# A change to a kernel

A Trainium2 kernel in Tile for eight cores. Each change is traced through the code before it is run; then its result is given, and at the end why.

## The inputs

From the reference program:

~~~python
kernel_name = 'mk_adaln_d1_jaxref_r8_846b46'
_drawn_inputs = setup_float32
def setup_float32(seed: int=0):
    np.random.seed(seed)
    _w = jnp.asarray
    def _L0_attn_setup():
        import jax, jax.numpy as jnp
        import numpy as np
        N_FILTERS = 128
        N_HEADS = 16
        key = jax.random.key(0)
        k1, k2, k3 = jax.random.split(key, 3)
        x = jax.random.normal(k1, (8, 128, N_FILTERS), dtype=jnp.float32)
        w_qkv = jax.random.normal(k2, (N_FILTERS, N_FILTERS * 3), dtype=jnp.float32) * (0.02 / N_FILTERS) ** 0.5
        w_out = jax.random.normal(k3, (N_FILTERS, N_FILTERS), dtype=jnp.float32) * (0.02 / N_FILTERS) ** 0.5
        return {'x': x, 'w_qkv': w_qkv, 'w_out': w_out}
    _L0_attn_in = _L0_attn_setup()
    def _L0_ffn_setup():
        import jax, jax.numpy as jnp
        import numpy as np
        TOP_K = 2
        EPS = 1e-20
        def _moe(x, w_router, w_gate, w_up, w_down):
            B, S, D = x.shape
            E = w_router.shape[1]
            xf = x.reshape(-1, D)
            T = xf.shape[0]
            scores = jax.nn.softmax(xf @ w_router, axis=-1)
            topk_w, topk_idx = jax.lax.top_k(scores, TOP_K)
            topk_w = topk_w / (jnp.sum(topk_w, axis=-1, keepdims=True) + EPS)
            comb = jnp.zeros((T, E), dtype=xf.dtype).at[jnp.arange(T)[:, None], topk_idx].set(topk_w)
            g = jnp.einsum('td,edh->eth', xf, w_gate)
            u = jnp.einsum('td,edh->eth', xf, w_up)
            h = jax.nn.silu(g) * u
            out_e = jnp.einsum('eth,ehd->etd', h, w_down)
            y = jnp.einsum('etd,te->td', out_e, comb)
            return y.reshape(B, S, D)
        key = jax.random.key(0)
        ks = jax.random.split(key, 5)
        B, S, D, E, H = (2, 256, 128, 8, 176)
        sd = 1.0 / np.sqrt(D)
        sh = 1.0 / np.sqrt(H)
        return {'x': jax.random.normal(ks[0], (B, S, D), dtype=jnp.float32), 'w_router': jax.random.normal(ks[1], (D, E), dtype=jnp.float32) * sd, 'w_gate': jax.random.normal(ks[2], (E, D, H), dtype=jnp.float32) * sd, 'w_up': jax.random.normal(ks[3], (E, D, H), dtype=jnp.float32) * sd, 'w_down': jax.random.normal(ks[4], (E, H, D), dtype=jnp.float32) * sh}
    _L0_ffn_in = _L0_ffn_setup()
    _L0_c = _w((lambda *s: np.random.randn(*s).astype(np.float32) * 0.05)(8, 128))
    _L0_wmod = _w((lambda *s: np.random.randn(*s).astype(np.float32) * 0.05)(128, 6 * 128) * 128 ** (-0.5))
    _d = {'L0_attn_x': _L0_attn_in['x'], 'L0_attn_w_qkv': _L0_attn_in['w_qkv'], 'L0_attn_w_out': _L0_attn_in['w_out'], 'L0_ffn_w_router': _L0_ffn_in['w_router'], 'L0_ffn_w_gate': _L0_ffn_in['w_gate'], 'L0_ffn_w_up': _L0_ffn_in['w_up'], 'L0_ffn_w_down': _L0_ffn_in['w_down'], 'L0_c': _L0_c, 'L0_wmod': _L0_wmod}
    _x0 = _d['L0_attn_x']
    _d['L0_attn_x'] = jax.random.normal(jax.random.fold_in(jax.random.key(0), 1), (8, 512, 128), dtype=_x0.dtype)
    del _x0
    return _d
def setup_float32(seed=0):
    import zlib
    import numpy as np
    out = dict(_drawn_inputs(seed))
    spreads = {}
    factors = {'L0_attn_w_qkv': 22.25, 'L0_attn_w_out': 22.821}
    for name, (base, spread) in spreads.items():
        noise = np.random.default_rng([zlib.crc32(name.encode()), seed]).standard_normal(out[name].shape)
        drawn = base * np.exp(spread * noise) if base else spread * noise
        out[name] = jnp.asarray(drawn.astype(out[name].dtype))
    for name, factor in factors.items():
        out[name] = (out[name] * factor).astype(out[name].dtype)
    return out
def setup_inputs():
    return {k: jnp.asarray(v).astype(jnp.bfloat16) for k, v in setup_float32(0).items()}
~~~

## The kernel

This version passes the check below.

~~~python
from contextlib import ExitStack
import concourse.bass as bass
from concourse import mybir
F32 = mybir.dt.float32
BF16 = mybir.dt.bfloat16
ACT = mybir.ActivationFunctionType
OP = mybir.AluOpType
PSUM = bass.MemoryType.PSUM
N = 512
D = 128
H = 16
E = 8
HID = 176
NJ = E * HID // 128
EPS = 1e-5
SCALE = 128.0 ** -0.5
def input_shard_spec():
    mesh = ("core_a", "core_b", "hbm")
    return {"L0_attn_x": (mesh, None, None), "L0_c": (mesh, None)}
def pieces():
    out = []
    for j in range(NJ):
        lo, hi = j * 128, (j + 1) * 128
        for e in range(lo // HID, (hi - 1) // HID + 1):
            a, b = max(lo, e * HID), min(hi, (e + 1) * HID)
            out.append((j, e, a - lo, b - lo, a - e * HID, b - e * HID))
    return out
def kernel(tc, ins, outs):
    nc = tc.nc
    x_d, c_d = ins["L0_attn_x"], ins["L0_c"]
    out = outs[0]
    with ExitStack() as st:
        cp = st.enter_context(tc.tile_pool(name="const", bufs=1))
        wk = st.enter_context(tc.tile_pool(name="work", bufs=2))
        pp = st.enter_context(tc.tile_pool(name="probs", bufs=3))
        ps_s = st.enter_context(tc.tile_pool(name="ps_s", bufs=2, space=PSUM))
        ps_av = st.enter_context(tc.tile_pool(name="ps_av", bufs=1, space=PSUM))
        ps_m = st.enter_context(tc.tile_pool(name="ps_m", bufs=3, space=PSUM))
        xs = cp.tile([128, 4, D], BF16, name="xs")
        nc.sync.dma_start(out=xs[:], in_=x_d[0].rearrange("(j p) d -> p j d", p=128))
        cT = cp.tile([128, 1], BF16, name="cT")
        nc.scalar.dma_start(out=cT[:], in_=c_d[:, :].rearrange("o k -> k o"))
        wmod = cp.tile([128, 6 * D], BF16, name="wmod")
        nc.scalar.dma_start(out=wmod[:], in_=ins["L0_wmod"][:, :])
        wqkv = cp.tile([128, 3 * D], BF16, name="wqkv")
        nc.sync.dma_start(out=wqkv[:], in_=ins["L0_attn_w_qkv"][:, :])
        wo = cp.tile([128, D], BF16, name="wo")
        nc.sync.dma_start(out=wo[:], in_=ins["L0_attn_w_out"][:, :])
        wr = cp.tile([128, E], BF16, name="wr")
        nc.sync.dma_start(out=wr[:], in_=ins["L0_ffn_w_router"][:, :])
        wg = cp.tile([128, E, HID], BF16, name="wg")
        nc.sync.dma_start(out=wg[:], in_=ins["L0_ffn_w_gate"].rearrange("e d h -> d e h"))
        wu = cp.tile([128, E, HID], BF16, name="wu")
        nc.sync.dma_start(out=wu[:], in_=ins["L0_ffn_w_up"].rearrange("e d h -> d e h"))
        wd = cp.tile([128, NJ, D], BF16, name="wd")
        nc.sync.dma_start(
            out=wd[:],
            in_=ins["L0_ffn_w_down"].rearrange("e h d -> (e h) d").rearrange("(j p) d -> p j d", p=128),
        )
        ident = cp.tile([128, 128], BF16, name="ident")
        nc.gpsimd.memset(ident[:], 1.0)
        nc.gpsimd.affine_select(out=ident[:], in_=ident[:], pattern=[[-1, 128]], compare_op=OP.is_equal,
                                fill=0.0, base=0, channel_multiplier=1)
        mask = cp.tile([128, 8], F32, name="mask")
        nc.gpsimd.memset(mask[:], 1.0)
        nc.gpsimd.affine_select(out=mask[:], in_=mask[:], pattern=[[-8, 8]], compare_op=OP.is_ge,
                                fill=0.0, base=0, channel_multiplier=1)
        nc.gpsimd.affine_select(out=mask[:], in_=mask[:], pattern=[[8, 8]], compare_op=OP.is_ge,
                                fill=0.0, base=7, channel_multiplier=-1)
        ind = cp.tile([128, 8], F32, name="ind")
        nc.gpsimd.memset(ind[:], 1.0)
        nc.gpsimd.affine_select(out=ind[:], in_=ind[:], pattern=[[-1, 8]], compare_op=OP.is_equal,
                                fill=0.0, base=-64, channel_multiplier=1)
        nhalf = cp.tile([128, 4], F32, name="nhalf")
        nc.gpsimd.memset(nhalf[:], -0.5)
        epst = cp.tile([128, 1], F32, name="epst")
        nc.gpsimd.memset(epst[:], EPS)
        P = pieces()
        wuz = cp.tile([128, len(P), 128], BF16, name="wuz")
        nc.gpsimd.memset(wuz[:], 0.0)
        vt = cp.tile([128, 4, H, 9], BF16, name="vt")
        nc.gpsimd.memset(vt[:], 1.0)
        qT = cp.tile([128, 2, N], BF16, name="qT")
        nc.gpsimd.memset(qT[:], 0.0)
        kT = cp.tile([128, 2, N], BF16, name="kT")
        nc.gpsimd.memset(kT[:], 0.0)
        tc_ = cp.tile([128, 1], F32, name="tc_")
        nc.scalar.activation(out=tc_[:], in_=cT[:], func=ACT.Tanh, scale=0.5)
        ch = cp.tile([128, 1], F32, name="ch")
        nc.gpsimd.tensor_scalar(out=ch[:], in0=cT[:], scalar1=0.5, scalar2=None, op0=OP.mult)
        s1 = cp.tile([128, 128], BF16, name="s1")
        nc.scalar.activation(out=s1[:], in_=tc_[:].to_broadcast([128, 128]), func=ACT.Identity, scale=ch[:], bias=ch[:])
        pmod = ps_m.tile([128, 512], F32, tag="m", name="pmod")
        for j in range(6):
            nc.tensor.matmul(pmod[:, j:j + 1], lhsT=wmod[:, j * D:(j + 1) * D], rhs=s1[:, 0:1], start=True, stop=True)
        for i, j in enumerate((2, 5)):
            nc.tensor.matmul(pmod[:, 128 * (i + 1):128 * (i + 2)], lhsT=s1[:], rhs=wmod[:, j * D:(j + 1) * D],
                             start=True, stop=True)
        st1 = cp.tile([128, 4, 6], F32, name="st1")
        mv1 = cp.tile([128, 4, 2], F32, name="mv1")
        for t in range(4):
            nc.vector.bn_stats(out=st1[:, t, :], in_=xs[:, t, :])
        for t in range(4):
            nc.vector.bn_aggr(out=mv1[:, t, :], in_=st1[:, t, :])
        sd1 = cp.tile([128, 4], F32, name="sd1")
        nc.scalar.activation(out=sd1[:], in_=mv1[:, :, 1], func=ACT.Sqrt, bias=epst[:], scale=1.0)
        modT = cp.tile([128, 6], F32, name="modT")
        nc.vector.tensor_copy(out=modT[:], in_=pmod[:, 0:6])
        m1 = cp.tile([128, 6], F32, name="m1")
        nc.vector.tensor_scalar(out=m1[:], in0=modT[:], scalar1=1.0, scalar2=None, op0=OP.add)
        rs1 = cp.tile([128, 4], F32, name="rs1")
        nc.vector.reciprocal(out=rs1[:], in_=sd1[:])
        xn = cp.tile([128, 4, D], BF16, name="xn1")
        ptr = ps_m.tile([128, 512], BF16, tag="m", name="ptr")
        for t in range(4):
            nc.vector.tensor_scalar(out=xn[:, t, :], in0=xs[:, t, :], scalar1=mv1[:, t, 0:1], scalar2=rs1[:, t:t + 1],
                                    op0=OP.subtract, op1=OP.mult)
            nc.tensor.transpose(ptr[:, t * 128:(t + 1) * 128], xn[:, t, :], ident[:])
        hT = cp.tile([128, N], BF16, name="hT")
        nc.vector.tensor_scalar(out=hT[:, 0:256], in0=ptr[:, 0:256], scalar1=m1[:, 1:2], scalar2=modT[:, 0:1],
                                op0=OP.mult, op1=OP.add)
        nc.scalar.activation(out=hT[:, 256:512], in_=ptr[:, 256:512], func=ACT.Identity, scale=m1[:, 1:2],
                             bias=modT[:, 0:1])
        pq = ps_s.tile([128, 1024], F32, tag="s", name="pq")
        pk = ps_s.tile([128, 1024], F32, tag="s", name="pk")
        for hf in range(2):
            nc.tensor.matmul(pk[0:64, hf * 512:(hf + 1) * 512], lhsT=wqkv[:, D + hf * 64:D + (hf + 1) * 64], rhs=hT[:],
                             start=True, stop=True)
            nc.tensor.matmul(pq[0:64, hf * 512:(hf + 1) * 512], lhsT=wqkv[:, hf * 64:(hf + 1) * 64], rhs=hT[:],
                             start=True, stop=True)
        pv = ps_m.tile([128, 512], F32, tag="m", name="pv")
        for t in range(4):
            nc.tensor.matmul(pv[:, t * 128:(t + 1) * 128], lhsT=hT[:, t * 128:(t + 1) * 128], rhs=wqkv[:, 2 * D:3 * D],
                             start=True, stop=True)
        km = cp.tile([128, H, N], BF16, name="km")
        def mask_k(eng, h):
            eng.tensor_scalar(out=km[:, h, :], in0=kT[:, h // 8, :], scalar1=mask[:, h % 8:h % 8 + 1],
                              scalar2=ind[:, h % 8:h % 8 + 1], op0=OP.mult, op1=OP.add)
        nc.vector.tensor_copy(out=kT[0:64, 0, :], in_=pk[0:64, 0:512])
        nc.scalar.copy(out=qT[0:64, 0, :], in_=pq[0:64, 0:512])
        mask_k(nc.vector, 0)
        mask_k(nc.vector, 1)
        nc.scalar.copy(out=qT[0:64, 1, :], in_=pq[0:64, 512:1024])
        nc.vector.tensor_copy(out=kT[0:64, 1, :], in_=pk[0:64, 512:1024])
        mask_k(nc.vector, 2)
        mask_k(nc.gpsimd, 3)
        nc.vector.tensor_copy(out=vt[:, :, :, 0:8], in_=pv[:].rearrange("p (t h e) -> p t h e", t=4, h=H))
        for h in range(4, H):
            mask_k(nc.vector if h % 2 else nc.gpsimd, h)
        gab = cp.tile([128, 256], F32, name="gab")
        sgn = cp.tile([128, 256], F32, name="sgn")
        nc.vector.tensor_scalar(out=sgn[:], in0=pmod[:, 128:384], scalar1=0.0, scalar2=2.0, op0=OP.is_ge, op1=OP.mult)
        nc.vector.tensor_scalar(out=gab[:], in0=pmod[:, 128:384], scalar1=-1.0, scalar2=None, op0=OP.mult)
        nc.vector.scalar_tensor_tensor(out=gab[:], in0=gab[:], scalar=0.25, in1=pmod[:, 128:384], op0=OP.max, op1=OP.max)
        nc.vector.scalar_tensor_tensor(out=gab[:], in0=sgn[:], scalar=-1.0, in1=gab[:], op0=OP.add, op1=OP.mult)
        wog = cp.tile([128, D], BF16, name="wog")
        nc.gpsimd.tensor_tensor(out=wog[:], in0=wo[:], in1=gab[:, 0:128], op=OP.mult)
        for i, (j, e, a, b, ha, hb) in enumerate(P):
            nc.gpsimd.tensor_copy(out=wuz[:, i, a:b], in_=wu[:, e, ha:hb])
        gbh = cp.tile([128, 128], F32, name="gbh")
        nc.gpsimd.tensor_scalar(out=gbh[:], in0=gab[:, 128:256], scalar1=0.5, scalar2=None, op0=OP.mult)
        wdg = cp.tile([128, NJ, D], BF16, name="wdg")
        nc.gpsimd.tensor_tensor(out=wdg[:], in0=wd[:], in1=gbh[:].unsqueeze(1).to_broadcast([128, NJ, D]), op=OP.mult)
        wgf = wg[:].rearrange("p e h -> p (e h)")
        ysb = cp.tile([128, 4, D], BF16, name="ysb")
        C = 128
        HG = 2
        def attention(ci):
            q0 = ci * C
            av = ps_av.tile([128, H, 9], F32, tag="av", name="av")
            for g in range(H // HG):
                s = ps_s.tile([128, HG, 4, C], F32, tag="s", name="s")
                for i in range(HG):
                    h = g * HG + i
                    for kb in range(4):
                        nc.tensor.matmul(s[:, i, kb, :], lhsT=km[:, h, kb * 128:(kb + 1) * 128],
                                         rhs=qT[:, h // 8, q0:q0 + C], start=True, stop=True)
                p = pp.tile([128, HG, 4, C], BF16, tag="p", name="p")
                nc.scalar.activation(out=p[:], in_=s[:], func=ACT.Exp, scale=SCALE)
                for i in range(HG):
                    h = g * HG + i
                    for kb in range(4):
                        nc.tensor.matmul(av[:, h, :], lhsT=p[:, i, kb, :], rhs=vt[:, kb, h, :],
                                         start=(kb == 0), stop=(kb == 3))
            return av
        def project(ci, av):
            rl = wk.tile([128, H, 1], F32, tag="rl", name="rl")
            nc.vector.reciprocal(out=rl[:], in_=av[:, :, 8:9])
            o = wk.tile([128, H, 8], BF16, tag="o", name="o")
            nc.vector.tensor_tensor(out=o[:], in0=av[:, :, 0:8], in1=rl[:].to_broadcast([128, H, 8]), op=OP.mult)
            po = ps_m.tile([128, C], BF16, tag="m", name="po")
            nc.tensor.transpose(po[:], o[:].rearrange("p h e -> p (h e)"), ident[:])
            oT = wk.tile([128, C], BF16, tag="oT", name="oT")
            nc.vector.tensor_copy(out=oT[:], in_=po[:])
            pa = ps_m.tile([128, D], F32, tag="m", name="pa")
            nc.tensor.matmul(pa[:], lhsT=oT[:], rhs=wog[:], start=True, stop=True)
            x1 = wk.tile([128, D], F32, tag="x1", name="x1")
            nc.vector.tensor_tensor(out=x1[:], in0=pa[:], in1=xs[:, ci, :], op=OP.add)
            st_ = wk.tile([128, 6], F32, name="st2", tag="st2")
            mv = wk.tile([128, 2], F32, name="mv2", tag="mv2")
            nc.vector.bn_stats(out=st_[:], in_=x1[:])
            nc.vector.bn_aggr(out=mv[:], in_=st_[:])
            rs = wk.tile([128, 1], F32, name="rs2", tag="rs2")
            ve = wk.tile([128, 1], F32, name="ve2", tag="ve2")
            nc.vector.tensor_scalar(out=ve[:], in0=mv[:, 1:2], scalar1=EPS, scalar2=None, op0=OP.add)
            nc.gpsimd.tensor_tensor(out=rs[:], in0=ve[:], in1=nhalf[:, 0:1], op=OP.pow)
            xn2 = wk.tile([128, D], BF16, name="xn2", tag="xn2")
            nc.vector.tensor_scalar(out=xn2[:], in0=x1[:], scalar1=mv[:, 0:1], scalar2=rs[:], op0=OP.subtract, op1=OP.mult)
            pt = ps_m.tile([128, C], BF16, tag="m", name="pt")
            nc.tensor.transpose(pt[:], xn2[:], ident[:])
            h2 = wk.tile([128, C], BF16, tag="h2", name="h2")
            nc.vector.tensor_scalar(out=h2[:], in0=pt[:], scalar1=m1[:, 4:5], scalar2=modT[:, 3:4], op0=OP.mult, op1=OP.add)
            return x1, h2
        def moe(ci, x1, h2):
            pr = ps_m.tile([128, E], F32, tag="m", name="pr")
            nc.tensor.matmul(pr[:], lhsT=h2[:], rhs=wr[:], start=True, stop=True)
            top = wk.tile([128, 8], F32, tag="top", name="top")
            nc.vector.max(out=top[:], in_=pr[:])
            nm = wk.tile([128, 1], F32, tag="nm", name="nm")
            nc.vector.tensor_scalar(out=nm[:], in0=top[:, 0:1], scalar1=-1.0, scalar2=None, op0=OP.mult)
            ex = wk.tile([128, E], F32, tag="ex", name="ex")
            z = wk.tile([128, 1], F32, tag="z", name="z")
            nc.scalar.activation(out=ex[:], in_=pr[:], func=ACT.Exp, bias=nm[:], accum_out=z[:])
            es = wk.tile([128, E], F32, tag="es", name="es")
            s12 = wk.tile([128, 1], F32, tag="s12", name="s12")
            nc.vector.scalar_tensor_tensor(out=es[:], in0=pr[:], scalar=top[:, 1:2], in1=ex[:],
                                           op0=OP.is_ge, op1=OP.mult, accum_out=s12[:])
            sz = wk.tile([128, 1], F32, tag="sz", name="sz")
            nc.vector.scalar_tensor_tensor(out=sz[:], in0=z[:], scalar=1e-20, in1=s12[:], op0=OP.mult, op1=OP.add)
            nc.vector.reciprocal(out=sz[:], in_=sz[:])
            cb = wk.tile([128, E], BF16, tag="cb", name="cb")
            nc.vector.tensor_scalar(out=cb[:], in0=es[:], scalar1=sz[:], scalar2=None, op0=OP.mult)
            xe = wk.tile([128, E, C], BF16, tag="xe", name="xe")
            for e in range(0, E, 4):
                pb = ps_m.tile([128, 4, C], F32, tag="m", name="pb")
                for i in range(4):
                    nc.tensor.matmul(pb[:, i, :], lhsT=cb[:, e + i:e + i + 1].to_broadcast([128, 128]), rhs=ident[:],
                                     start=True, stop=True)
                nc.vector.tensor_tensor(out=xe[:, e:e + 4, :], in0=pb[:], in1=h2[:].unsqueeze(1).to_broadcast([128, 4, C]),
                                        op=OP.mult)
            hh = wk.tile([128, NJ, C], BF16, tag="hh", name="hh")
            JB = 2
            for j0 in range(0, NJ, JB):
                n = min(JB, NJ - j0)
                gu = ps_m.tile([128, 2, JB, C], F32, tag="m", name="gu")
                for i in range(n):
                    j = j0 + i
                    nc.tensor.matmul(gu[:, 0, i, :], lhsT=wgf[:, j * 128:(j + 1) * 128], rhs=h2[:], start=True, stop=True)
                    mine = [(i_, q[1]) for i_, q in enumerate(P) if q[0] == j]
                    for k, (i_, e) in enumerate(mine):
                        nc.tensor.matmul(gu[:, 1, i, :], lhsT=wuz[:, i_, :], rhs=xe[:, e, :], start=(k == 0),
                                         stop=(k == len(mine) - 1))
                tg = wk.tile([128, JB, C], BF16, tag="tg", name="tg", bufs=3)
                nc.scalar.activation(out=tg[:, 0:n], in_=gu[:, 0, 0:n], func=ACT.Tanh, scale=0.5)
                hg = wk.tile([128, JB, C], BF16, tag="hg", name="hg", bufs=3)
                nc.vector.scalar_tensor_tensor(out=hg[:, 0:n], in0=tg[:, 0:n], scalar=1.0, in1=gu[:, 0, 0:n],
                                               op0=OP.add, op1=OP.mult)
                nc.vector.tensor_tensor(out=hh[:, j0:j0 + n], in0=hg[:, 0:n], in1=gu[:, 1, 0:n], op=OP.mult)
            py = ps_m.tile([128, D], F32, tag="m", name="py")
            for j in range(NJ):
                nc.tensor.matmul(py[:], lhsT=hh[:, j, :], rhs=wdg[:, j, :], start=(j == 0), stop=(j == NJ - 1))
            nc.vector.tensor_tensor(out=ysb[:, ci, :], in0=py[:], in1=x1[:], op=OP.add)
        for ci in range(N // C):
            av = attention(ci)
            x1, h2 = project(ci, av)
            moe(ci, x1, h2)
        every = cp.tile([128, 8, 4 * D], BF16, name="every")
        with tc.collective(replica_groups=[list(range(8))], shared_outs=[every[:]], sems=1) as cc:
            (recv,) = cc.sems
            cc.remote_dma_broadcast_einops(every[:], ysb[:].rearrange("p j d -> p (j d)"), remote_sem=recv,
                                           repeat="R p f -> S p R f")
            cc.wait_inc(recv, 16, acquire=[every[:]])
        for r in range(8):
            eng = (nc.sync, nc.scalar)[r % 2]
            eng.dma_start(out=out[r].rearrange("(j p) d -> p j d", p=128),
                          in_=every[:, r, :].rearrange("p (j d) -> p j d", j=4))
~~~

## The check

Each version is built for the chip and then run in the instruction-level simulator with its race detector on. The run must end, and the outputs must be finite and agree with the reference within bounds. A version can fail by a data race, a semaphore race, a deadlock, NaN or inf, wrong values, a read of memory that it has not written, or a refusal by the build. The simulator fills memory that was never written with NaN and refuses most reads of bytes that still belong to an earlier tile. Tile gives a tile its slot at its first write; tiles of one tag take their slots in the order in which the code first writes them, while other ready work may be reordered; a deadlock over slots is found when the kernel is built.

## Change 1, to the kernel above

~~~diff
--- before.py
+++ after.py
@@ -37,7 +37,7 @@
         ps_av = st.enter_context(tc.tile_pool(name="ps_av", bufs=1, space=PSUM))
         ps_m = st.enter_context(tc.tile_pool(name="ps_m", bufs=3, space=PSUM))
         xs = cp.tile([128, 4, D], BF16, name="xs")
-        nc.sync.dma_start(out=xs[:], in_=x_d[0].rearrange("(j p) d -> p j d", p=128))
+        nc.sync.dma_start(out=xs[:], in_=x_d[0].rearrange("(p j) d -> p j d", p=128))
         cT = cp.tile([128, 1], BF16, name="cT")
         nc.scalar.dma_start(out=cT[:], in_=c_d[:, :].rearrange("o k -> k o"))
         wmod = cp.tile([128, 6 * D], BF16, name="wmod")
@@ -57,10 +57,16 @@
             out=wd[:],
             in_=ins["L0_ffn_w_down"].rearrange("e h d -> (e h) d").rearrange("(j p) d -> p j d", p=128),
         )
+        ET = mybir.EngineType
+        st.enter_context(tc.manual_schedule(engines={ET.PE, ET.Activation, ET.DVE, ET.Pool}))
+        junk = cp.tile([128, 512], BF16, name="junk")
+        nc.vector.memset(junk[:], 0.0)
         ident = cp.tile([128, 128], BF16, name="ident")
         nc.gpsimd.memset(ident[:], 1.0)
         nc.gpsimd.affine_select(out=ident[:], in_=ident[:], pattern=[[-1, 128]], compare_op=OP.is_equal,
                                 fill=0.0, base=0, channel_multiplier=1)
+        nhalf = cp.tile([128, 4], F32, name="nhalf")
+        nc.gpsimd.memset(nhalf[:], -0.5)
         mask = cp.tile([128, 8], F32, name="mask")
         nc.gpsimd.memset(mask[:], 1.0)
         nc.gpsimd.affine_select(out=mask[:], in_=mask[:], pattern=[[-8, 8]], compare_op=OP.is_ge,
@@ -71,127 +77,127 @@
         nc.gpsimd.memset(ind[:], 1.0)
         nc.gpsimd.affine_select(out=ind[:], in_=ind[:], pattern=[[-1, 8]], compare_op=OP.is_equal,
                                 fill=0.0, base=-64, channel_multiplier=1)
-        nhalf = cp.tile([128, 4], F32, name="nhalf")
-        nc.gpsimd.memset(nhalf[:], -0.5)
-        epst = cp.tile([128, 1], F32, name="epst")
-        nc.gpsimd.memset(epst[:], EPS)
         P = pieces()
+        qT = cp.tile([128, 2, N], BF16, name="qT")
+        nc.vector.memset(qT[64:128], 0.0)
+        kT = cp.tile([128, 2, N], BF16, name="kT")
+        nc.vector.memset(kT[64:128], 0.0)
         wuz = cp.tile([128, len(P), 128], BF16, name="wuz")
-        nc.gpsimd.memset(wuz[:], 0.0)
+        nc.vector.memset(wuz[:], 0.0)
         vt = cp.tile([128, 4, H, 9], BF16, name="vt")
-        nc.gpsimd.memset(vt[:], 1.0)
-        qT = cp.tile([128, 2, N], BF16, name="qT")
-        nc.gpsimd.memset(qT[:], 0.0)
-        kT = cp.tile([128, 2, N], BF16, name="kT")
-        nc.gpsimd.memset(kT[:], 0.0)
         tc_ = cp.tile([128, 1], F32, name="tc_")
         nc.scalar.activation(out=tc_[:], in_=cT[:], func=ACT.Tanh, scale=0.5)
         ch = cp.tile([128, 1], F32, name="ch")
         nc.gpsimd.tensor_scalar(out=ch[:], in0=cT[:], scalar1=0.5, scalar2=None, op0=OP.mult)
         s1 = cp.tile([128, 128], BF16, name="s1")
         nc.scalar.activation(out=s1[:], in_=tc_[:].to_broadcast([128, 128]), func=ACT.Identity, scale=ch[:], bias=ch[:])
+        warm = ps_s.tile([128, 512], F32, tag="s", name="warm")
+        for i in range(7):
+            nc.tensor.matmul(warm[:], lhsT=junk[:, 0:128], rhs=junk[:], start=True, stop=True)
         pmod = ps_m.tile([128, 512], F32, tag="m", name="pmod")
         for j in range(6):
             nc.tensor.matmul(pmod[:, j:j + 1], lhsT=wmod[:, j * D:(j + 1) * D], rhs=s1[:, 0:1], start=True, stop=True)
         for i, j in enumerate((2, 5)):
             nc.tensor.matmul(pmod[:, 128 * (i + 1):128 * (i + 2)], lhsT=s1[:], rhs=wmod[:, j * D:(j + 1) * D],
                              start=True, stop=True)
+        for i in range(3):
+            nc.tensor.matmul(warm[:], lhsT=junk[:, 0:128], rhs=junk[:], start=True, stop=True)
         st1 = cp.tile([128, 4, 6], F32, name="st1")
         mv1 = cp.tile([128, 4, 2], F32, name="mv1")
-        for t in range(4):
-            nc.vector.bn_stats(out=st1[:, t, :], in_=xs[:, t, :])
-        for t in range(4):
-            nc.vector.bn_aggr(out=mv1[:, t, :], in_=st1[:, t, :])
-        sd1 = cp.tile([128, 4], F32, name="sd1")
-        nc.scalar.activation(out=sd1[:], in_=mv1[:, :, 1], func=ACT.Sqrt, bias=epst[:], scale=1.0)
-        modT = cp.tile([128, 6], F32, name="modT")
-        nc.vector.tensor_copy(out=modT[:], in_=pmod[:, 0:6])
-        m1 = cp.tile([128, 6], F32, name="m1")
-        nc.vector.tensor_scalar(out=m1[:], in0=modT[:], scalar1=1.0, scalar2=None, op0=OP.add)
+        ve1 = cp.tile([128, 4], F32, name="ve1")
         rs1 = cp.tile([128, 4], F32, name="rs1")
-        nc.vector.reciprocal(out=rs1[:], in_=sd1[:])
+        for u in range(2):
+            for t in (2 * u, 2 * u + 1):
+                nc.vector.bn_stats(out=st1[:, t, :], in_=xs[:, t, :])
+            for t in (2 * u, 2 * u + 1):
+                nc.vector.bn_aggr(out=mv1[:, t, :], in_=st1[:, t, :])
+            sl = slice(2 * u, 2 * u + 2)
+            nc.vector.tensor_scalar(out=ve1[:, sl], in0=mv1[:, sl, 1], scalar1=EPS, scalar2=None, op0=OP.add)
+            nc.gpsimd.tensor_tensor(out=rs1[:, sl], in0=ve1[:, sl], in1=nhalf[:, sl], op=OP.pow)
         xn = cp.tile([128, 4, D], BF16, name="xn1")
         ptr = ps_m.tile([128, 512], BF16, tag="m", name="ptr")
+        modT = cp.tile([128, 6], F32, name="modT")
+        m1 = cp.tile([128, 6], F32, name="m1")
         for t in range(4):
+            if t == 2:
+                nc.vector.tensor_copy(out=modT[:], in_=pmod[:, 0:6])
+                nc.vector.tensor_scalar(out=m1[:], in0=modT[:], scalar1=1.0, scalar2=None, op0=OP.add)
             nc.vector.tensor_scalar(out=xn[:, t, :], in0=xs[:, t, :], scalar1=mv1[:, t, 0:1], scalar2=rs1[:, t:t + 1],
                                     op0=OP.subtract, op1=OP.mult)
             nc.tensor.transpose(ptr[:, t * 128:(t + 1) * 128], xn[:, t, :], ident[:])
+        pm = cp.tile([128, 256], F32, name="pm")
+        nc.scalar.copy(out=pm[:], in_=pmod[:, 128:384])
         hT = cp.tile([128, N], BF16, name="hT")
-        nc.vector.tensor_scalar(out=hT[:, 0:256], in0=ptr[:, 0:256], scalar1=m1[:, 1:2], scalar2=modT[:, 0:1],
+        nc.scalar.activation(out=hT[:, 0:256], in_=ptr[:, 0:256], func=ACT.Identity, scale=m1[:, 1:2],
+                             bias=modT[:, 0:1])
+        nc.vector.tensor_scalar(out=hT[:, 256:512], in0=ptr[:, 256:512], scalar1=m1[:, 1:2], scalar2=modT[:, 0:1],
                                 op0=OP.mult, op1=OP.add)
-        nc.scalar.activation(out=hT[:, 256:512], in_=ptr[:, 256:512], func=ACT.Identity, scale=m1[:, 1:2],
-                             bias=modT[:, 0:1])
-        pq = ps_s.tile([128, 1024], F32, tag="s", name="pq")
-        pk = ps_s.tile([128, 1024], F32, tag="s", name="pk")
-        for hf in range(2):
-            nc.tensor.matmul(pk[0:64, hf * 512:(hf + 1) * 512], lhsT=wqkv[:, D + hf * 64:D + (hf + 1) * 64], rhs=hT[:],
-                             start=True, stop=True)
-            nc.tensor.matmul(pq[0:64, hf * 512:(hf + 1) * 512], lhsT=wqkv[:, hf * 64:(hf + 1) * 64], rhs=hT[:],
-                             start=True, stop=True)
+        km = cp.tile([128, H, N], BF16, name="km")
+        def mask_k(h):
+            nc.vector.tensor_scalar(out=km[:, h, :], in0=kT[:, h // 8, :], scalar1=mask[:, h % 8:h % 8 + 1],
+                                    scalar2=ind[:, h % 8:h % 8 + 1], op0=OP.mult, op1=OP.add)
+        def project_qk(base, hf, name):
+            t = ps_m.tile([128, 512], F32, tag="m", name=name)
+            nc.tensor.matmul(t[0:64, :], lhsT=wqkv[:, base + hf * 64:base + (hf + 1) * 64], rhs=hT[:], start=True, stop=True)
+            return t
+        pk = project_qk(D, 0, "pk0")
+        nc.vector.tensor_copy(out=kT[0:64, 0, :], in_=pk[0:64, :])
+        pq = project_qk(0, 0, "pq0")
+        nc.scalar.copy(out=qT[0:64, 0, :], in_=pq[0:64, :])
+        mask_k(0)
+        mask_k(1)
         pv = ps_m.tile([128, 512], F32, tag="m", name="pv")
         for t in range(4):
             nc.tensor.matmul(pv[:, t * 128:(t + 1) * 128], lhsT=hT[:, t * 128:(t + 1) * 128], rhs=wqkv[:, 2 * D:3 * D],
                              start=True, stop=True)
-        km = cp.tile([128, H, N], BF16, name="km")
-        def mask_k(eng, h):
-            eng.tensor_scalar(out=km[:, h, :], in0=kT[:, h // 8, :], scalar1=mask[:, h % 8:h % 8 + 1],
-                              scalar2=ind[:, h % 8:h % 8 + 1], op0=OP.mult, op1=OP.add)
-        nc.vector.tensor_copy(out=kT[0:64, 0, :], in_=pk[0:64, 0:512])
-        nc.scalar.copy(out=qT[0:64, 0, :], in_=pq[0:64, 0:512])
-        mask_k(nc.vector, 0)
-        mask_k(nc.vector, 1)
-        nc.scalar.copy(out=qT[0:64, 1, :], in_=pq[0:64, 512:1024])
-        nc.vector.tensor_copy(out=kT[0:64, 1, :], in_=pk[0:64, 512:1024])
-        mask_k(nc.vector, 2)
-        mask_k(nc.gpsimd, 3)
-        nc.vector.tensor_copy(out=vt[:, :, :, 0:8], in_=pv[:].rearrange("p (t h e) -> p t h e", t=4, h=H))
-        for h in range(4, H):
-            mask_k(nc.vector if h % 2 else nc.gpsimd, h)
+        nc.gpsimd.memset(vt[:, :, :, 8:9], 1.0)
+        nc.scalar.copy(out=vt[:, :, :, 0:8], in_=pv[:].rearrange("p (t h e) -> p t h e", t=4, h=H))
+        C = 128
+        HG = 2
+        NG = H // HG
+        NC = N // C
+        ysb = cp.tile([128, 4, D], BF16, name="ysb")
+        wgf = wg[:].rearrange("p e h -> p (e h)")
         gab = cp.tile([128, 256], F32, name="gab")
         sgn = cp.tile([128, 256], F32, name="sgn")
-        nc.vector.tensor_scalar(out=sgn[:], in0=pmod[:, 128:384], scalar1=0.0, scalar2=2.0, op0=OP.is_ge, op1=OP.mult)
-        nc.vector.tensor_scalar(out=gab[:], in0=pmod[:, 128:384], scalar1=-1.0, scalar2=None, op0=OP.mult)
-        nc.vector.scalar_tensor_tensor(out=gab[:], in0=gab[:], scalar=0.25, in1=pmod[:, 128:384], op0=OP.max, op1=OP.max)
-        nc.vector.scalar_tensor_tensor(out=gab[:], in0=sgn[:], scalar=-1.0, in1=gab[:], op0=OP.add, op1=OP.mult)
         wog = cp.tile([128, D], BF16, name="wog")
-        nc.gpsimd.tensor_tensor(out=wog[:], in0=wo[:], in1=gab[:, 0:128], op=OP.mult)
-        for i, (j, e, a, b, ha, hb) in enumerate(P):
-            nc.gpsimd.tensor_copy(out=wuz[:, i, a:b], in_=wu[:, e, ha:hb])
         gbh = cp.tile([128, 128], F32, name="gbh")
-        nc.gpsimd.tensor_scalar(out=gbh[:], in0=gab[:, 128:256], scalar1=0.5, scalar2=None, op0=OP.mult)
         wdg = cp.tile([128, NJ, D], BF16, name="wdg")
-        nc.gpsimd.tensor_tensor(out=wdg[:], in0=wd[:], in1=gbh[:].unsqueeze(1).to_broadcast([128, NJ, D]), op=OP.mult)
-        wgf = wg[:].rearrange("p e h -> p (e h)")
-        ysb = cp.tile([128, 4, D], BF16, name="ysb")
-        C = 128
-        HG = 2
-        def attention(ci):
-            q0 = ci * C
-            av = ps_av.tile([128, H, 9], F32, tag="av", name="av")
-            for g in range(H // HG):
-                s = ps_s.tile([128, HG, 4, C], F32, tag="s", name="s")
-                for i in range(HG):
-                    h = g * HG + i
-                    for kb in range(4):
-                        nc.tensor.matmul(s[:, i, kb, :], lhsT=km[:, h, kb * 128:(kb + 1) * 128],
-                                         rhs=qT[:, h // 8, q0:q0 + C], start=True, stop=True)
-                p = pp.tile([128, HG, 4, C], BF16, tag="p", name="p")
-                nc.scalar.activation(out=p[:], in_=s[:], func=ACT.Exp, scale=SCALE)
-                for i in range(HG):
-                    h = g * HG + i
-                    for kb in range(4):
-                        nc.tensor.matmul(av[:, h, :], lhsT=p[:, i, kb, :], rhs=vt[:, kb, h, :],
-                                         start=(kb == 0), stop=(kb == 3))
-            return av
-        def project(ci, av):
+        sg, avs = {}, {}
+        def scores(G):
+            ci, g = divmod(G, NG)
+            s = ps_s.tile([128, HG, 4, C], F32, tag="s", name="s")
+            for i in range(HG):
+                h = g * HG + i
+                for kb in range(4):
+                    nc.tensor.matmul(s[:, i, kb, :], lhsT=km[:, h, kb * 128:(kb + 1) * 128],
+                                     rhs=qT[:, h // 8, ci * C:(ci + 1) * C], start=True, stop=True)
+            sg[G] = s
+        def probs(G):
+            p = pp.tile([128, HG, 4, C], BF16, tag="p", name="p")
+            nc.scalar.activation(out=p[:], in_=sg[G][:], func=ACT.Exp, scale=SCALE)
+            sg[G] = p
+        def values(G):
+            ci, g = divmod(G, NG)
+            if g == 0:
+                avs[ci] = ps_av.tile([128, H, 9], F32, tag="av", name="av")
+            for i in range(HG):
+                h = g * HG + i
+                for kb in range(4):
+                    nc.tensor.matmul(avs[ci][:, h, :], lhsT=sg[G][:, i, kb, :], rhs=vt[:, kb, h, :],
+                                     start=(kb == 0), stop=(kb == 3))
+        def finish(ci):
+            av = avs[ci]
             rl = wk.tile([128, H, 1], F32, tag="rl", name="rl")
             nc.vector.reciprocal(out=rl[:], in_=av[:, :, 8:9])
             o = wk.tile([128, H, 8], BF16, tag="o", name="o")
             nc.vector.tensor_tensor(out=o[:], in0=av[:, :, 0:8], in1=rl[:].to_broadcast([128, H, 8]), op=OP.mult)
+            yield
             po = ps_m.tile([128, C], BF16, tag="m", name="po")
             nc.tensor.transpose(po[:], o[:].rearrange("p h e -> p (h e)"), ident[:])
             oT = wk.tile([128, C], BF16, tag="oT", name="oT")
             nc.vector.tensor_copy(out=oT[:], in_=po[:])
+            yield
             pa = ps_m.tile([128, D], F32, tag="m", name="pa")
             nc.tensor.matmul(pa[:], lhsT=oT[:], rhs=wog[:], start=True, stop=True)
             x1 = wk.tile([128, D], F32, tag="x1", name="x1")
@@ -200,18 +206,18 @@
             mv = wk.tile([128, 2], F32, name="mv2", tag="mv2")
             nc.vector.bn_stats(out=st_[:], in_=x1[:])
             nc.vector.bn_aggr(out=mv[:], in_=st_[:])
-            rs = wk.tile([128, 1], F32, name="rs2", tag="rs2")
             ve = wk.tile([128, 1], F32, name="ve2", tag="ve2")
             nc.vector.tensor_scalar(out=ve[:], in0=mv[:, 1:2], scalar1=EPS, scalar2=None, op0=OP.add)
+            rs = wk.tile([128, 1], F32, name="rs2", tag="rs2")
             nc.gpsimd.tensor_tensor(out=rs[:], in0=ve[:], in1=nhalf[:, 0:1], op=OP.pow)
             xn2 = wk.tile([128, D], BF16, name="xn2", tag="xn2")
             nc.vector.tensor_scalar(out=xn2[:], in0=x1[:], scalar1=mv[:, 0:1], scalar2=rs[:], op0=OP.subtract, op1=OP.mult)
+            yield
             pt = ps_m.tile([128, C], BF16, tag="m", name="pt")
             nc.tensor.transpose(pt[:], xn2[:], ident[:])
             h2 = wk.tile([128, C], BF16, tag="h2", name="h2")
             nc.vector.tensor_scalar(out=h2[:], in0=pt[:], scalar1=m1[:, 4:5], scalar2=modT[:, 3:4], op0=OP.mult, op1=OP.add)
-            return x1, h2
-        def moe(ci, x1, h2):
+            yield
             pr = ps_m.tile([128, E], F32, tag="m", name="pr")
             nc.tensor.matmul(pr[:], lhsT=h2[:], rhs=wr[:], start=True, stop=True)
             top = wk.tile([128, 8], F32, tag="top", name="top")
@@ -230,6 +236,7 @@
             nc.vector.reciprocal(out=sz[:], in_=sz[:])
             cb = wk.tile([128, E], BF16, tag="cb", name="cb")
             nc.vector.tensor_scalar(out=cb[:], in0=es[:], scalar1=sz[:], scalar2=None, op0=OP.mult)
+            yield
             xe = wk.tile([128, E, C], BF16, tag="xe", name="xe")
             for e in range(0, E, 4):
                 pb = ps_m.tile([128, 4, C], F32, tag="m", name="pb")
@@ -238,6 +245,7 @@
                                      start=True, stop=True)
                 nc.vector.tensor_tensor(out=xe[:, e:e + 4, :], in0=pb[:], in1=h2[:].unsqueeze(1).to_broadcast([128, 4, C]),
                                         op=OP.mult)
+            yield
             hh = wk.tile([128, NJ, C], BF16, tag="hh", name="hh")
             JB = 2
             for j0 in range(0, NJ, JB):
@@ -246,6 +254,8 @@
                 for i in range(n):
                     j = j0 + i
                     nc.tensor.matmul(gu[:, 0, i, :], lhsT=wgf[:, j * 128:(j + 1) * 128], rhs=h2[:], start=True, stop=True)
+                for i in range(n):
+                    j = j0 + i
                     mine = [(i_, q[1]) for i_, q in enumerate(P) if q[0] == j]
                     for k, (i_, e) in enumerate(mine):
                         nc.tensor.matmul(gu[:, 1, i, :], lhsT=wuz[:, i_, :], rhs=xe[:, e, :], start=(k == 0),
@@ -256,14 +266,55 @@
                 nc.vector.scalar_tensor_tensor(out=hg[:, 0:n], in0=tg[:, 0:n], scalar=1.0, in1=gu[:, 0, 0:n],
                                                op0=OP.add, op1=OP.mult)
                 nc.vector.tensor_tensor(out=hh[:, j0:j0 + n], in0=hg[:, 0:n], in1=gu[:, 1, 0:n], op=OP.mult)
+                if j0 % 4 == 2:
+                    yield
+            yield
             py = ps_m.tile([128, D], F32, tag="m", name="py")
             for j in range(NJ):
                 nc.tensor.matmul(py[:], lhsT=hh[:, j, :], rhs=wdg[:, j, :], start=(j == 0), stop=(j == NJ - 1))
             nc.vector.tensor_tensor(out=ysb[:, ci, :], in0=py[:], in1=x1[:], op=OP.add)
-        for ci in range(N // C):
-            av = attention(ci)
-            x1, h2 = project(ci, av)
-            moe(ci, x1, h2)
+        def opening():
+            mask_k(2)
+            mask_k(3)
+            pk1 = project_qk(D, 1, "pk1")
+            pq1 = project_qk(0, 1, "pq1")
+            nc.vector.tensor_copy(out=qT[0:64, 1, :], in_=pq1[0:64, :])
+            yield
+            mask_k(4)
+            mask_k(5)
+            nc.vector.tensor_copy(out=kT[0:64, 1, :], in_=pk1[0:64, :])
+            nc.gpsimd.tensor_scalar(out=sgn[:], in0=pm[:], scalar1=0.0, scalar2=2.0, op0=OP.is_ge, op1=OP.mult)
+            nc.gpsimd.tensor_scalar(out=sgn[:], in0=sgn[:], scalar1=-1.0, scalar2=None, op0=OP.add)
+            nc.gpsimd.tensor_tensor(out=gab[:], in0=pm[:], in1=sgn[:], op=OP.mult)
+            nc.gpsimd.tensor_scalar(out=gab[:], in0=gab[:], scalar1=0.25, scalar2=None, op0=OP.max)
+            nc.gpsimd.tensor_tensor(out=gab[:], in0=gab[:], in1=sgn[:], op=OP.mult)
+            nc.gpsimd.tensor_tensor(out=wog[:], in0=wo[:], in1=gab[:, 0:128], op=OP.mult)
+            nc.gpsimd.tensor_scalar(out=gbh[:], in0=gab[:, 128:256], scalar1=0.5, scalar2=None, op0=OP.mult)
+            for i, (j, e, a, b, ha, hb) in enumerate(P):
+                nc.gpsimd.tensor_copy(out=wuz[:, i, a:b], in_=wu[:, e, ha:hb])
+            nc.gpsimd.tensor_tensor(out=wdg[:], in0=wd[:], in1=gbh[:].unsqueeze(1).to_broadcast([128, NJ, D]), op=OP.mult)
+            yield
+            for h in range(6, H, 2):
+                mask_k(h)
+                mask_k(h + 1)
+                yield
+        scores(0)
+        side = [opening()]
+        for G in range(NC * NG):
+            probs(G)
+            for q in side[:1]:
+                if next(q, 0) == 0:
+                    side.pop(0)
+            if G == 0:
+                scores(1)
+            if G + 2 < NC * NG:
+                scores(G + 2)
+            values(G)
+            if G % NG == NG - 1:
+                side.append(finish(G // NG))
+        for q in side:
+            for _ in q:
+                pass
         every = cp.tile([128, 8, 4 * D], BF16, name="every")
         with tc.collective(replica_groups=[list(range(8))], shared_outs=[every[:]], sems=1) as cc:
             (recv,) = cc.sems
@@ -272,5 +323,5 @@
             cc.wait_inc(recv, 16, acquire=[every[:]])
         for r in range(8):
             eng = (nc.sync, nc.scalar)[r % 2]
-            eng.dma_start(out=out[r].rearrange("(j p) d -> p j d", p=128),
+            eng.dma_start(out=out[r].rearrange("(p j) d -> p j d", p=128),
                           in_=every[:, r, :].rearrange("p (j d) -> p j d", j=4))
~~~

### Trace

1. The diff, in order.
   - `xs` load and final store: `(j p)` becomes `(p j)`, on the token axis of `x_d` and `out`.
   - `manual_schedule` opens for PE, Activation, DVE and Pool. `junk` is added; `nhalf` moves up; `epst` goes.
   - `qT`, `kT` and `wuz` are memset on Vector, the first two on partitions 64 to 127 only. The full `vt` memset goes.
   - `warm` joins PSUM tag "s": 7 + 3 matmuls.
   - The first norm uses `ve1` and a Pool `pow` for `rs1`. `pm` copies `pmod[:, 128:384]`. The `hT` halves swap engines.
   - `pq`/`pk` become half-size tiles of tag "m". `mask_k` moves to Vector, mostly inside `opening()`.
   - Attention splits into `scores`, `probs`, `values`; `project` and `moe` become the generator `finish`; the main loop runs G = 0..31 with a `side` list.

2. Token order: does `(p j)` still pair input with output? Token 4p+j sits at `xs[p, j]`, and the result goes to `ysb[p, j]`. Attention has no mask over positions, and both queries and keys follow the same permutation. The store uses `out[r].rearrange("(p j) d -> p j d", p=128)`, which inverts the load.

3. Small new writers. `nhalf` is memset before the first `pow`. `ident` is complete before the transposes. `kT` and `qT` rows 64 to 127 are zeroed by the memsets, and rows 0 to 63 come from the copies. `vt[:, :, :, 8:9]` is set to 1.0 and 0:8 comes from `pv`, so all nine columns are covered. `gab` becomes sgn·max(sgn·x, 0.25), the same function as the old sequence. Pool reads `pm` in SBUF, not `pmod` in PSUM, which respects the Trainium skill's PSUM page: GpSimd has no PSUM access.

4. PSUM space: tag "s" holds 2·4·128·4 B = 4 KiB, two banks, times two slots: four banks. `av` is 16·9·4 = 576 B, one bank. Tag "m" has three single-bank slots. The total is eight banks, which fits.

5. Slots of "s": `warm` takes one and `scores(0)` the other. `scores(1)` needs `warm`, whose last matmul is earlier on PE. `scores(2)` needs the tile read by `probs(0)`, which is already in Activation's stream. This ring moves.

6. Is each `km` head written before `scores` reads it? Before the loop `mask_k(0)` and `mask_k(1)` run. At G=0 the first `next` runs `mask_k(2)`, `mask_k(3)`, the pk1/pq1 projections and the `qT` copy, then yields. Next `scores(1)` reads heads 2 and 3, which are ready. Then `if G + 2 < NC * NG: scores(G + 2)` runs `scores(2)`, which reads `km[:, 4]` and `km[:, 5]`. Their writers, `mask_k(4)` and `mask_k(5)`, stand after the first yield and are reached at G=1.

7. The lag persists. Iteration G writes heads 2G+2 and 2G+3, while `scores(G + 2)` in the same iteration needs 2G+4 and 2G+5. At G=1 heads 6 and 7 are read but written at G=2; at G=5 heads 14 and 15 are read but written at G=6. No earlier line writes `km` for heads 4 to 15, so the first chunk's matmuls would read never-written bytes. That is a real fault, visible once the kernel executes.

8. Next question: does the single `av` slot come free in time? `ps_av` has `bufs=1`. A new `av` is first written in `values(G)` at G = 0, 8, 16, 24, and the last reads of an `av` are the reciprocal and multiply in the first segment of `finish(ci)`.

9. Count `opening`: two yields, then five from `range(6, H, 2)` = 6, 8, 10, 12, 14, so seven. The calls at G=0..6 stop at yields, and the eighth call at G=7 returns 0 and pops it. `side.append(finish(0))` follows at the end of G=7.

10. G=8: the first call of `finish(0)` emits the reads of `av` for chunk 0, then `values(8)` takes the slot for chunk 1. DVE's reads precede PE's writes in code, so this turnover is sound.

11. Count `finish`: yields after `o`, `oT`, `xn2`, `h2`, `cb`, `xe` make six. The loop has NJ = 11, so j0 = 0, 2, 4, 6, 8, 10; `if j0 % 4 == 2` yields at 2, 6 and 10, making nine. The bare `yield` after it makes ten. Hence eleven calls are needed, while a chunk gives only eight iterations and `side[:1]` advances one generator once per iteration.

12. `finish(0)` therefore takes G=8 through G=18, with the `py` matmuls and the `ysb` add emitted in the call at G=18. `finish(1)`, appended at G=15, gets its first call at G=19. Yet `values(16)` at G=16 first-writes the `av` of chunk 2, which needs the one slot still held by chunk 1, whose readers appear only at G=19.

13. Could those readers move ahead? `manual_schedule` names PE and DVE, so those streams keep the written order. PE stands at `values(16)` until DVE has run the reciprocal of `finish(1)`. On DVE that reciprocal follows the G=18 line `nc.vector.tensor_tensor(out=ysb[:, ci, :], in0=py[:], in1=x1[:], op=OP.add)`. That add needs `py`, whose matmuls follow `values(16)` on PE. PE waits on DVE and DVE waits on PE: a closed cycle, with no second `av` slot to break it.

14. Remaining: the drain loop after G=31 cannot help, since the block occurs at G=16. The collective and its count of 16 are unchanged, and the final store differs only in token order.

15. Weighing: two faults hold on every schedule. The unwritten `km` heads would show only in execution, at `scores(2)`. The `av` slot cycle is one that allocation meets while the kernel is being built, before any simulated instruction. The forecast is a deadlock over the `av` slot at `values(16)`, with the uninitialised `km` read second should execution ever begin.

Verdict before the run: it deadlocks (chance of passing: 2 in 100).

### Result

The version deadlocked.

~~~text
concourse.bass_interp.DeadlockException: Deadlock detected!
Tile av_739 (needed by I-740, InstMatmult from kernel.py::187) is waiting for a slot of tag 'av' (without tag= or offset=, a tile's tag is its name) of pool 'ps_av' (bufs=1); all of that tag's slots are held by av_468.
If the tiles on a line above must be live at the same time, raise bufs= for their tag or give some of them another tag.
Core 0, ins I-741, InstMatmult from kernel.py::187 deadlocked waiting for instruction I-740, InstMatmult from kernel.py::187 to start in instruction I-741
Core 0, ins I-742, InstMatmult from kernel.py::187 deadlocked waiting for instruction I-741, InstMatmult from kernel.py::187 to start in instruction I-742
Core 0, ins I-747, InstMatmult from kernel.py::187 deadlocked waiting for instruction I-746, InstMatmult from kernels/tile_own_a
~~~

## Trying a fix

Step 13 found this: av_739 is chunk 2's tile in `values(16)`, and av_468 is chunk 1's, whose readers are not emitted until G=19. They must precede the next chunk's `values`. Steps 6 and 7's late `km` heads need mending too, since this stop hid them.

~~~diff
--- before.py
+++ after.py
@@ -277,10 +277,10 @@
             mask_k(2)
             mask_k(3)
+            mask_k(4)
+            mask_k(5)
             pk1 = project_qk(D, 1, "pk1")
             pq1 = project_qk(0, 1, "pq1")
             nc.vector.tensor_copy(out=qT[0:64, 1, :], in_=pq1[0:64, :])
             yield
-            mask_k(4)
-            mask_k(5)
             nc.vector.tensor_copy(out=kT[0:64, 1, :], in_=pk1[0:64, :])
             nc.gpsimd.tensor_scalar(out=sgn[:], in0=pm[:], scalar1=0.0, scalar2=2.0, op0=OP.is_ge, op1=OP.mult)
@@ -294,5 +294,4 @@
                 nc.gpsimd.tensor_copy(out=wuz[:, i, a:b], in_=wu[:, e, ha:hb])
             nc.gpsimd.tensor_tensor(out=wdg[:], in0=wd[:], in1=gbh[:].unsqueeze(1).to_broadcast([128, NJ, D]), op=OP.mult)
-            yield
             for h in range(6, H, 2):
                 mask_k(h)
@@ -312,5 +311,7 @@
             values(G)
             if G % NG == NG - 1:
-                side.append(finish(G // NG))
+                q = finish(G // NG)
+                next(q)
+                side.append(q)
         for q in side:
             for _ in q:
~~~

Each chunk's `av` is now read at G=7, 15, 23 and 31, before the next chunk's first `values`. The added risk is the two-slot `rl` and `o` rings: `o` of chunk 0 is read at G=8 and of chunk 1 at G=18, before chunks 2 and 3 reuse those slots. `opening` writes heads 2G+4 and 2G+5 at iteration G, just ahead of `scores(G + 2)`, and `kT` half 1 before head 8. A pass is expected. Chance of passing: 90 in 100.

The patched version passed the check.

The run confirms that the two repairs together pass, though neither was tested alone and the patched version was not run on a chip. The patch cures the fault. It gives up some freedom on DVE: chunk 1's reciprocal, now written at G=15, stands before chunk 0's later work. A chunk still brings ten further calls against eight iterations, so `finish` still falls behind. Another place to mend is the single `next(q, 0)` per G.

## Why change 1 failed

The next tile's first write waits for the last reader of a one-slot tile, so that reader must not depend, by data or by the order of a stream that keeps written order, on anything behind that write. Here the reciprocal of `finish(1)` did. Writing the reader before the next first write keeps the rule. The rule comes from `bufs=1`, `manual_schedule` and the message; the original kernel kept it by calling `project` on each `av` before the next `attention`. The second rule is that a `km` head must be written before the `scores` call that reads it. The original wrote all sixteen heads before the first `attention`.

On a chip. The build stops while the instructions are being ordered, so no program exists and nothing reaches a chip.

The trace in hindsight. The forecast was right, by the right cause. Steps 11 to 13 decided it, and their counts of eleven calls, G=18 and G=19 hold on a recount. Step 13 rested on `manual_schedule` keeping written order, whose code is not printed; the message shows PE matmuls waiting on the one before and, as far as it is printed, says nothing of DVE. The second fault, steps 6 and 7, is real in the code but no run showed it, as the build stopped first. The patched version mends it, since call G of `opening()` writes heads 2G+4 and 2G+5 before `scores(G + 2)`.

To carry over. When work is split into generators advanced inside a fixed-order loop, count the calls each needs against the calls each chunk gives, and check that a one-slot tile's last reader is emitted before the next tile's first write, or at least waits for nothing that stands behind that write. Check likewise that each side-written operand precedes the lookahead that reads it.
